# A change to a kernel

A Trainium2 kernel in raw Bass. Each change is traced through the code before it is run; then its result is given, and at the end why.

## The inputs

The reference program's inputs, by name, type and shape:

~~~text
x: float32 [16, 128, 128]
ctx_1024: float32 [16, 128, 128]
mask_BxSxS_ik0: int32 [16, 128, 128]
mask_BxSxS2_if1: int32 [16, 128, 128]
L0_xattn_sa_wq: float32 [128, 128]
L0_xattn_sa_bq: float32 [128]
L0_xattn_sa_wk: float32 [128, 128]
L0_xattn_sa_bk: float32 [128]
L0_xattn_sa_wv: float32 [128, 128]
L0_xattn_sa_bv: float32 [128]
L0_xattn_sa_wo: float32 [128, 128]
L0_xattn_sa_bo: float32 [128]
L0_xattn_ca_wq: float32 [128, 128]
L0_xattn_ca_bq: float32 [128]
L0_xattn_ca_wk: float32 [128, 128]
L0_xattn_ca_bk: float32 [128]
L0_xattn_ca_wv: float32 [128, 128]
L0_xattn_ca_bv: float32 [128]
L0_xattn_ca_wo: float32 [128, 128]
L0_xattn_ca_bo: float32 [128]
L0_xattn_r_w: float32 [128, 8]
L0_xattn_r_b: float32 [8]
L0_xattn_e_w1: float32 [8, 128, 512]
L0_xattn_e_b1: float32 [8, 512]
L0_xattn_e_w2: float32 [8, 512, 128]
L0_xattn_e_b2: float32 [8, 128]
L0_xattn_n1_g: float32 [128]
L0_xattn_n1_b: float32 [128]
L0_xattn_n2_g: float32 [128]
L0_xattn_n2_b: float32 [128]
L0_xattn_n3_g: float32 [128]
L0_xattn_n3_b: float32 [128]
L1_xattn_norm1_w: float32 [128]
L1_xattn_norm2_w: float32 [128]
L1_xattn_norm3_w: float32 [128]
L1_xattn_sa_wq: float32 [128, 128]
L1_xattn_sa_wk: float32 [128, 128]
L1_xattn_sa_wv: float32 [128, 128]
L1_xattn_sa_wo: float32 [128, 128]
L1_xattn_ca_wq: float32 [128, 128]
L1_xattn_ca_wk: float32 [128, 128]
L1_xattn_ca_wv: float32 [128, 128]
L1_xattn_ca_wo: float32 [128, 128]
L1_xattn_gate_w: float32 [8, 128]
L1_xattn_exp_w1: float32 [8, 512, 128]
L1_xattn_exp_w2: float32 [8, 128, 512]
L1_xattn_sh_w1: float32 [512, 128]
L1_xattn_sh_w2: float32 [128, 512]
~~~

## The kernel

This version passes the check below. Parts that the changes do not touch are left out, as marked.

~~~python
from contextlib import ExitStack
import concourse.bass as bass
from concourse import mybir
F32 = mybir.dt.float32
F32R = mybir.dt.float32r
BF16 = mybir.dt.bfloat16
I32 = mybir.dt.int32
ALU = mybir.AluOpType
ACT = mybir.ActivationFunctionType
AX = mybir.AxisListType
B, S, D = 16, 128, 128
H, HD = 16, 8
E0, E1, HID = 8, 9, 512
NE = 8
GB = 4
GROUPS = B // GB
T = GB * S
HC = HID // 128
HALF = H // 2
SR = 32
KR = HALF * HD + SR
LSTEPS = 2 * GB
PHASES = 4
STEPS = PHASES * LSTEPS
TURNS = GROUPS // 2
SLOTS = 4
L0_SLOTS = 11
SCALE = float(HD) ** -0.5
EPS = 1e-5
NEG = -65504.0
BIG = 1e30
ROWS = ["sa_bv", "ca_bv", "sa_bo", "ca_bo", "n1_g", "n1_b", "n2_g", "n2_b", "n3_g", "n3_b"]
COLS = ["n1_g", "n1_b", "n2_g", "n2_b", "norm1_w", "norm2_w", "norm3_w"]
class Signal:
    def __init__(self, sem, per):
        self.sem, self.per = sem, per
    def at(self, turn, k):
        return turn * self.per + k
def moe_first(m):
    return sum((E0, E1)[j // 2] for j in range(m))
def moe_pieces(l):
    n = (E0, E1)[l]
    out = [("h", 0, c) for c in range(HC)]
    for e in range(1, n):
        h, y = [("h", e, c) for c in range(HC)], [("y", e - 1, b) for b in range(GB)]
        if l == 0 and e == 2:
            out += [h[0], ("gt",), h[1], ("b2",), h[2], y[0], h[3], *y[1:]]
        else:
            out += [p for pair in zip(h, y) for p in pair]
    return out + [("y", n - 1, b) for b in range(GB)]
def moe_slots(m):
    first = SLOTS * (LSTEPS * (m + 1) + 1) + SLOTS - 1
    return first, (L0_SLOTS if m < 2 else SLOTS * (STEPS + 2) - first)
def moe_plan():
    plan = {}
    for m in range(3):
        ps = moe_pieces(m // 2)
        first, count = moe_slots(m)
        for i in range(count):
            lo, hi = (len(ps) * j // count for j in (i, i + 1))
            own = [("lg",)] * (i == 0) + [("le",)] * (i == 1) + ps[lo:hi]
            plan[first + i] = [(m, *x) for x in own]
    return plan
def two_layers(nc, x_tok, x_feat, ctx_feat, m_self, m_selfT, m_cross, m_crossT, att_w, w1_0, w2_0,
# ... lines 65 to 67 left out
    with ctx:
        def sb(name, shape, dt=F32):
            return ctx.enter_context(nc.sbuf_tensor(name, shape, dt))
        def sig(name, per):
            return Signal(ctx.enter_context(nc.semaphore(name)), per)
        WA = sb("WA", [128, 16, 128])
        W1 = [sb("W1a", [128, E0, HID]), sb("W1b", [128, E1, HID])]
        W2 = [sb("W2a", [128, E0, HC, D]), sb("W2b", [128, E1, HC, D])]
        GW = sb("GW", [128, 2, NE])
        RV = sb("RV", [128, len(ROWS) * D + NE])
        CV = sb("CV", [128, len(COLS)])
        CR = sb("CR", [128, 1])
        C64 = sb("C64", [64, 8])
        QB = sb("QB", [64, 4])
        B1 = sb("B1", [128, E0, HC])
        B2 = sb("B2", [NE, D])
        ID = sb("ID", [128, 128])
        IDB = sb("IDB", [128, 128], BF16)
        HM = sb("HM", [64, HALF])
        BEF = sb("BEF", [128, NE, NE])
        BS = sb("BS", [128, 2, D])
        EXPN = sb("EXPN", [128, 3])
        TICK = sb("TICK", [128, 3])
        Xin = sb("Xin", [128, GB, D])
        XFin = sb("XFin", [128, T])
        CF = [sb(f"CF{i}", [128, T]) for i in range(2)]
        X = [sb(f"X{i}", [128, GB, D]) for i in range(2)]
        XA = sb("XA", [128, T])
        XB = sb("XB", [128, T])
        XH = [sb(f"XH{i}", [128, T], F32R) for i in range(2)]
        XL = [sb(f"XL{i}", [128, T], F32R) for i in range(2)]
        XT = sb("XT", [128, 2, D])
        MI = sb("MI", [128, 2, GB, S], I32)
        MA = [sb(f"MA{i}", [128, 4, GB, S], BF16) for i in range(2)]
        MZ = sb("MZ", [128, 2, S])
        MF = sb("MF", [128, 2, GB, 4])
        K9 = sb("K9", [64, 2, 2, S])
        KX = [sb(f"KX{i}", [KR, H, S]) for i in range(3)]
        KB = sb("KB", [KR, H, S], BF16)
        Q9 = [sb(f"Q9{i}", [KR, 2, S]) for i in range(4)]
        QS = [sb(f"QS{i}", [KR, 2, S], BF16) for i in range(4)]
        VA = [sb(f"VA{i}", [128, H, HD + 1]) for i in range(4)]
        MX = sb("MX", [128, 2, H])
        NM = sb("NM", [128, 2, 2, SR])
        PT = sb("PT", [128, 2, 4, S])
        CA = sb("CA", [128, 2, H])
        CE = sb("CE", [128, 2, H])
        OT = sb("OT", [128, 2, 4, S])
        CW = sb("CW", [128, 2, H, HD + 1])
        OW = sb("OW", [128, H, HD + 1])
        RS = sb("RS", [128, 2, H])
        AN = sb("AN", [128, 2, D])
        AT = sb("AT", [128, 2, S])
        RR = sb("RR", [128, 2, D])
        BN = sb("BN", [128, 2, 6])
        MV = sb("MV", [128, 2, 2])
        SQ = sb("SQ", [128, D])
        SS = sb("SS", [128, 2])
        RE = sb("RE", [128, 2])
        RD = sb("RD", [128, 2])
        YN = sb("YN", [128, 2, D])
        YG = sb("YG", [128, D])
        JB = sb("JB", [128, GB, 6])
        JM = sb("JM", [128, GB, 2])
        JS = sb("JS", [128, GB])
        JE = sb("JE", [128, GB])
        JD = sb("JD", [128, 2, GB])
        JT = sb("JT", [128, GB, D])
        WH = sb("WH", [128, 2, HID], F32R)
        WL = sb("WL", [128, 2, HID], F32R)
        HT = sb("HT", [128, 2, HC, T])
        LG = sb("LG", [128, GB, NE])
        LM = sb("LM", [128, GB])
        LZ = sb("LZ", [128, GB, NE])
        LE = sb("LE", [128, GB, NE])
        GT = sb("GT", [128, GB, NE, NE])
        EQ = sb("EQ", [128, GB, NE, NE])
        RK = sb("RK", [128, GB, NE])
        GE = sb("GE", [128, GB, NE])
        GS = sb("GS", [128, GB])
        GR = sb("GR", [128, GB])
        G = sb("G", [128, GB, NE])
        GTT = JT[0:NE]
        bank = [ctx.enter_context(nc.psum_tensor(f"bank{i}", [128, 512], F32)) for i in range(8)]
        OB, TB, MB, PB = bank[2:6]
        PK, PV, PQ = PB[0:64, 0:256], PB[:, 256:384], PB[0:64, 0:256]
        S1_TWO, S2_TWO = LSTEPS + 2, LSTEPS + 1
        def s1_bank(n, g):
            return bank[(0, 7)[g % 2]] if n < S1_TWO else bank[0]
        def s2_bank(n, g):
            return bank[(1, 6)[g % 2]] if n < S2_TWO else bank[1]
        def h_bank(m, e, c):
            return bank[(6, 0, 1, 2)[c] if m == 3 else (6, 7)[c % 2] if e == 0 else 6]
        def y_bank(m, e):
            return bank[(7, 3)[e % 2]] if m == 3 else bank[7]
# ... lines 163 to 174 left out
        N, N0 = STEPS, STEPS // 2
        EX = moe_first(4)
# ... lines 177 to 251 left out
        def row(name):
            i = ROWS.index(name)
            return RV[:, i * D:(i + 1) * D]
        def col(name):
            i = COLS.index(name)
            return CV[:, i:i + 1]
        def stage(n):
            ph, s = divmod(n, LSTEPS)
            return ph // 2, ph % 2, s // GB, s % GB
        def tok(t, b):
            return t[:, b * S:(b + 1) * S]
        def q_input(n):
            l, g, a, b = stage(n)
            return tok([[XFin, XB], [XA, XB]][l][a], b)
        def kv_input(n):
            l, g, a, b = stage(n)
            return tok(CF[g] if a else [XFin, XA][l], b)
        def hidden_done(m, k):
            return (hr, HC * E0 * (m % 2) + k) if m < 2 else (hs, HC * E1 * (m % 2) + k)
        plan = moe_plan()
        def pieces(n, g):
            return plan.get(SLOTS * n + g, ())
        def ends(n):
            return [m for m in range(2) if (sum(moe_slots(m)) - 1) // SLOTS == n]
# ... lines 276 to 279 left out
        def _(sp):
# ... lines 281 to 284 left out
            def x_load(g):
                sp.dma_start(Xin[:], x_tok[:, bass.ds(g * GB, GB), :]).then_inc(x_in.sem, 16)
            def xf_load(g):
                sp.dma_start(XFin[:], x_feat[:, bass.ds(g * T, T)]).then_inc(xf_in.sem, 16)
            def c_load(g, half):
                sp.dma_start(CF[half][:], ctx_feat[:, bass.ds(g * T, T)])\
                    .then_inc(c_in[half].sem, 16)
            def m_load(g, a):
                for i, m in enumerate(((m_self, m_selfT), (m_cross, m_crossT))[a]):
                    sp.dma_start(MI[:, i], m[:, bass.ds(g * GB, GB), :]).then_inc(m_in.sem, 16)
            xf_load(0)
            for tile, src in consts:
                if src is None:
                    r = rows if tile is RV else before
                    src = bass.AP(r.tensor, 0, [[0, 128], [1, r.shape[1]]])
                    dst = tile[:] if tile is RV else tile[:].rearrange("p i j -> p (i j)")
                    sp.dma_start(dst, src).then_inc(w_in.sem, 16)
# ... lines 302 to 349 left out
        N_CONST = 11
        @block.tensor
        def _(pe):
# ... lines 353 to 356 left out
            with pe.Fori(0, TURNS) as it:
                def w_of(n):
                    l, g, a, b = stage(n)
                    return (2 * l + a) * 4
                def proj_kv(n):
                    l, g, a, b = stage(n)
                    if l == 0 and a == 0 and b == 0:
                        pe.wait_ge(xf_in.sem, xf_in.at(it, 16 * (g + 1)))
                    if l == 0 and a == 1 and b == 0:
                        pe.wait_ge(c_in[g].sem, c_in[g].at(it, 16))
                    if l == 1 and a == 0 and b == 0:
                        pe.wait_ge(jxc.sem, jxc.at(it, g + 1))
                    if n:
                        pe.wait_ge(qs.sem, qs.at(it, n))
                    w = w_of(n)
                    for h in range(2):
                        pe.matmul(PK[:, h * S:(h + 1) * S], WA[:, w + 1, h * 64:h * 64 + 64],
                                  kv_input(n), start=True, stop=True)
                    pe.matmul(PV, kv_input(n), WA[:, w + 2, :], start=True, stop=True)\
                        .then_inc(pk.sem, 1)
                def proj_q(n):
                    l, g, a, b = stage(n)
                    pe.wait_ge(va.sem, va.at(it, n + 1))
                    if n - 2 >= N0:
                        pe.wait_ge(cw.sem, cw.at(it, n - 2 - N0 + 1))
                    if a == 1:
                        pe.wait_ge(xtc.sem, xtc.at(it, n - GB + 1))
                    w = w_of(n)
                    for h in range(2):
                        mm = pe.matmul(PQ[:, h * S:(h + 1) * S], WA[:, w, h * 64:h * 64 + 64],
                                       q_input(n), start=True, stop=True)
                    mm.then_inc(pq.sem, 1)
                def scores1(n, g):
                    l, gr_, a, b = stage(n)
                    if g == 0:
                        pe.wait_ge(kb.sem, kb.at(it, n + 1))
                        pe.wait_ge(qs.sem, qs.at(it, n + 1))
                        if n == 2 * LSTEPS or n == 3 * LSTEPS:
                            pe.wait_ge(ma.sem, ma.at(it, 2 * gr_ + 2))
                    q = 4 * n + g
                    free = q if n >= S1_TWO else q - 1
                    if free > 0:
                        pe.wait_ge(mx.sem, mx.at(it, free))
                    o = s1_bank(n, g)
                    if l:
                        pe.matmul(o[:], IDB[:],
                                  MA[gr_][:, 2 * a, b:b + 1, :].broadcast_to((128, 4, S)),
                                  start=True, stop=False, skip_group_check=True)
                    pe.matmul(o[:], QS[n % 4][:, g // 2, :], KB[:, 4 * g:4 * g + 4, :],
                              start=not l, stop=True, skip_group_check=True).then_inc(s1.sem, 1)
                def shift_rows(n):
                    pe.wait_ge(nm.sem, nm.at(it, n + 1))
                    if n == 1:
                        pe.wait_ge(nmc.sem, nmc.at(it, 1))
                    if n == 2:
                        pe.wait_ge(atc.sem, atc.at(it, 1))
                    if n >= 3:
                        pe.wait_ge(xtc.sem, xtc.at(it, n - 2))
                    for h in range(2):
                        mm = pe.transpose(MB[0:SR, h * S:(h + 1) * S], NM[:, n % 2, h, :], ID[:])
                    mm.then_inc(nmt.sem, 1)
                def scores2(n, g):
                    l, gr_, a, b = stage(n)
                    q = 4 * n + g
                    if g == 0:
                        pe.wait_ge(kx.sem, kx.at(it, n + 1))
                        pe.wait_ge(nmc.sem, nmc.at(it, n + 1))
                    free = q if n >= S2_TWO else q - 1
                    if free > 0:
                        pe.wait_ge(ex.sem, ex.at(it, free))
                    o = s2_bank(n, g)
                    if l:
                        pe.matmul(o[:], IDB[:],
                                  MA[gr_][:, 2 * a + 1, b:b + 1, :].broadcast_to((128, 4, S)),
                                  start=True, stop=False, skip_group_check=True)
                    for j in range(4):
                        mm = pe.matmul(o[:, j * S:(j + 1) * S], KX[n % 3][:, 4 * g + j, :],
                                       Q9[n % 4][:, g // 2, :], start=not l, stop=True,
                                       skip_group_check=True)
                    mm.then_inc(s2.sem, 1)
                def values(n, g):
                    pe.wait_ge(ex.sem, ex.at(it, 4 * n + g + 1))
                    if g == 0:
                        pe.wait_ge(va.sem, va.at(it, n + 1))
                        if n:
                            pe.wait_ge(otc.sem, otc.at(it, n))
                    for j in range(4):
                        mm = pe.matmul(OB[32 * j:32 * j + HD + 1, g * S:(g + 1) * S],
                                       VA[n % 4][:, 4 * g + j, :], PT[:, g % 2, j, :],
                                       start=True, stop=True, skip_group_check=True)
                    mm.then_inc(av.sem, 1)
                def masked_values(n):
                    l, g, a, b = stage(n)
                    pe.wait_ge(mz.sem, mz.at(it, n - N0 + 1))
                    pe.wait_ge(va.sem, va.at(it, min(n + 3, N)))
                    pe.wait_ge(qs.sem, qs.at(it, min(n + 2, N)))
                    if n > N0:
                        pe.wait_ge(cw.sem, cw.at(it, n - N0))
                    pe.matmul(PB[:, 0:H * (HD + 1)], MZ[:, n % 2, :],
                              VA[n % 4][:].rearrange("p h d -> p (h d)"), start=True, stop=True)\
                        .then_inc(wz.sem, 1)
                def token_major(n):
                    pe.wait_ge(otc.sem, otc.at(it, n + 1))
                    if n:
                        pe.wait_ge(rr.sem, rr.at(it, n))
                    for g in range(4):
                        mm = pe.transpose(TB[:, g * 128:(g + 1) * 128], OT[:, n % 2, g, :], ID[:])
                    mm.then_inc(ott.sem, 1)
                def heads_back(n):
                    pe.wait_ge(an.sem, an.at(it, n + 1))
                    if n + 1 < N:
                        pe.wait_ge(nmc.sem, nmc.at(it, n + 2))
                    else:
                        pe.wait_ge(xtc.sem, xtc.at(it, n - 1))
                    pe.transpose(MB[:, 0:128], AN[:, n % 2, :], ID[:]).then_inc(ant.sem, 1)
                def out_proj(n):
                    pe.wait_ge(atc.sem, atc.at(it, n + 1))
                    pe.matmul(TB[:, 0:128], AT[:, n % 2, :], WA[:, w_of(n) + 3, :],
                              start=True, stop=True).then_inc(zo.sem, 1)
                def feature_major(n):
                    pe.wait_ge(yn.sem, yn.at(it, n + 1))
                    if n + 1 < N:
                        pe.wait_ge(atc.sem, atc.at(it, n + 2))
                    else:
                        pe.wait_ge(xtc.sem, xtc.at(it, n))
                    pe.transpose(MB[:, 0:128], YN[:, n % 2, :], ID[:]).then_inc(xtt.sem, 1)
                def layer_input(m):
                    pe.wait_ge(jy.sem, jy.at(it, m + 1))
                    for b in range(GB):
                        mm = pe.transpose(bank[6][:, b * 128:(b + 1) * 128], JT[:, b, :], ID[:])
                    mm.then_inc(jxt.sem, 1)
                def logits(m):
                    l, g = divmod(m, 2)
                    pe.wait_ge(xl.sem, xl.at(it, (m + 1) * GB))
                    if m == 0:
                        pe.wait_ge(mx.sem, mx.at(it, 4 * S1_TWO))
                        pe.wait_ge(ex.sem, ex.at(it, 4 * S2_TWO))
                    else:
                        pe.wait_ge(acc.sem, acc.at(it, moe_first(m)))
                    if m in (1, 2):
                        pe.wait_ge(jxc.sem, jxc.at(it, m))
                    for b in range(GB):
                        for x in (XH, XL):
                            mm = pe.matmul(bank[7][:, b * NE:(b + 1) * NE],
                                           tok(x[g], b).bitcast(F32), GW[:, l, :],
                                           start=x is XH, stop=x is XL)
                    mm.then_inc(lgt.sem, 1)
                    if m == 3:
                        pe.wait_ge(mx.sem, mx.at(it, 4 * N))
                        pe.wait_ge(ex.sem, ex.at(it, 4 * N))
                        pe.wait_ge(otc.sem, otc.at(it, N))
                        pe.wait_ge(rr.sem, rr.at(it, N))
                def hidden(m, e, c):
                    l, g = divmod(m, 2)
                    k = HC * e + c
                    back = HC if m == 3 else 2 if k <= HC else 1
                    if m < 3 and k == 1:
                        pe.wait_ge(lg.sem, lg.at(it, m + 1))
                    if k >= back:
                        sig_, at = hidden_done(m, k - back + 1)
                        pe.wait_ge(sig_.sem, sig_.at(it, at))
                    if c == 0:
                        pe.wait_ge(wl.sem, wl.at(it, moe_first(m) + e + 1))
                    slot = (moe_first(m) + e) % 2
                    for i, (w, x) in enumerate(((WH, XH), (WH, XL), (WL, XH))):
                        mm = pe.matmul(h_bank(m, e, c)[:], w[:, slot, c * 128:(c + 1) * 128],
                                       x[g][:], start=i == 0, stop=i == 2)
                    mm.then_inc(ht.sem, 1)
                def expert_out(m, e, b):
                    l, g = divmod(m, 2)
                    if b == 0:
                        sig_, at = hidden_done(m, HC * (e + 1))
                        pe.wait_ge(sig_.sem, sig_.at(it, at))
                        if e == 0:
                            pe.wait_ge(lg.sem, lg.at(it, m + 1))
                        elif e == 1 and l == 0:
                            pe.wait_ge(xb2.sem, xb2.at(it, m + 1))
                        elif m == 3 and e >= 2:
                            pe.wait_ge(acc.sem, acc.at(it, moe_first(m) + e - 1))
                        elif m < 3:
                            pe.wait_ge(acc.sem, acc.at(it, moe_first(m) + e))
                    for c in range(HC):
                        mm = pe.matmul(y_bank(m, e)[:, b * 128:(b + 1) * 128],
                                       HT[:, e % 2, c, b * 128:(b + 1) * 128],
                                       W2[l][:, e, c, :], start=(c == 0), stop=(c == HC - 1),
                                       skip_group_check=True)
                    if b == GB - 1:
                        mm.then_inc(yt.sem, 1)
                def gates_back(m):
                    pe.wait_ge(gg.sem, gg.at(it, m + 1))
                    pe.wait_ge(acc.sem, acc.at(it, moe_first(m) + 1))
                    for b in range(GB):
                        mm = pe.transpose(bank[7][0:NE, b * 128:(b + 1) * 128], G[:, b, :], ID[:])
                    mm.then_inc(gtt.sem, 1)
                def gates_b2(m):
                    pe.wait_ge(gtc.sem, gtc.at(it, m + 1))
                    for b in range(GB):
                        mm = pe.matmul(bank[7][:, b * 128:(b + 1) * 128], GTT[:, b, :], B2[:],
                                       start=True, stop=True)
                    mm.then_inc(b2t.sem, 1)
                def experts(ps):
                    for m, kind, *at in ps:
                        if kind == "lg":
                            logits(m)
                        elif kind == "h":
                            hidden(m, *at)
                        elif kind == "y":
                            expert_out(m, *at)
                        elif kind == "gt":
                            gates_back(m)
                        elif kind == "b2":
                            gates_b2(m)
                proj_kv(0)
                proj_q(0)
                proj_kv(1)
                proj_q(1)
                proj_kv(2)
                for g in range(4):
                    scores1(0, g)
                shift_rows(0)
                for n in range(N + 2):
                    on, more, last = n < N, n + 1 < N, 1 <= n <= N
                    if more:
                        scores1(n + 1, 0)
                    if on:
                        scores2(n, 0)
                    if last:
                        token_major(n - 1)
                    if more:
                        scores1(n + 1, 1)
                    experts(pieces(n, 0))
                    if on:
                        if n >= N0:
                            masked_values(n)
                        scores2(n, 1)
                        values(n, 0)
                    if last:
                        heads_back(n - 1)
                    if more:
                        scores1(n + 1, 2)
                    experts(pieces(n, 1))
                    if last:
                        out_proj(n - 1)
                    if n >= 2:
                        feature_major(n - 2)
                    if on:
                        scores2(n, 2)
                        values(n, 1)
                    if n + 2 < N:
                        proj_q(n + 2)
                    if more:
                        scores1(n + 1, 3)
                    experts(pieces(n, 2))
                    for m in ends(n - 1):
                        layer_input(m)
                    if on:
                        scores2(n, 3)
                        values(n, 2)
                    if n + 3 < N:
                        proj_kv(n + 3)
                    experts(pieces(n, 3))
                    if more:
                        shift_rows(n + 1)
                    if on:
                        values(n, 3)
                experts(alone)
                pe.wait_ge(acc.sem, acc.at(it, EX))
        @block.scalar
        def _(act):
            act.wait_ge(w_in.sem, 16 * N_CONST)
            act.wait_ge(c_zero.sem, 1)
            for a in range(2):
                for h in range(2):
                    act.activation(QB[:, 2 * a + h:2 * a + h + 1], C64[:, 4 * a + h:4 * a + h + 1],
                                   ACT.Copy, scale=SCALE).then_inc(c_qb.sem, 1)
            act.activation(CR[:], col("norm1_w"), ACT.Copy, scale=float(D) ** 0.5)\
                .then_inc(c_qb.sem, 1)
            act.wait_ge(c_qb.sem, 5)
            with act.Fori(0, TURNS) as it:
                def queries(n):
                    l, g, a, b = stage(n)
                    act.wait_ge(pq.sem, pq.at(it, n + 1))
                    if l == 0:
                        for h in range(2):
                            i = act.activation(Q9[n % 4][0:64, h, :], PQ[:, h * S:(h + 1) * S],
                                               ACT.Identity, scale=SCALE,
                                               bias=QB[:, 2 * a + h:2 * a + h + 1])
                    else:
                        i = act.activation(Q9[n % 4][0:64, :, :].rearrange("p h t -> p (h t)"), PQ,
                                           ACT.Copy, scale=SCALE)
                    i.then_inc(q9.sem, 1)
                    act.wait_ge(q9.sem, q9.at(it, n + 1))
                    act.activation(QS[n % 4][0:64, :, :], Q9[n % 4][0:64, :, :], ACT.Copy)\
                        .then_inc(qs.sem, 1)
                def exps(n, g):
                    act.wait_ge(s2.sem, s2.at(it, 4 * n + g + 1))
                    act.activation(PT[:, g % 2], s2_bank(n, g)[:], ACT.Exp).then_inc(ex.sem, 1)
                def shift_copy(n):
                    act.wait_ge(nmt.sem, nmt.at(it, n + 1))
                    act.activation(Q9[n % 4][64:96, :, :],
                                   MB[0:SR, 0:2 * S].rearrange("p (h t) -> p h t", h=2),
                                   ACT.Copy).then_inc(nmc.sem, 1)
                    if n >= N0:
                        act.wait_ge(ca.sem, ca.at(it, n - N0 + 1))
                        act.activation(CE[:, n % 2], CA[:, n % 2], ACT.Exp).then_inc(ce.sem, 1)
                def values_copy(n):
                    act.wait_ge(av.sem, av.at(it, 4 * n + 4))
                    act.activation(OT[:, n % 2].rearrange("p g t -> p (g t)"), OB[:],
                                   ACT.Copy).then_inc(otc.sem, 1)
                def heads_copy(n):
                    act.wait_ge(ant.sem, ant.at(it, n + 1))
                    act.activation(AT[:, n % 2, :], MB[:, 0:128], ACT.Copy).then_inc(atc.sem, 1)
                def norm_scale(n):
                    l, g, a, b = stage(n)
                    name = [["n1", "n2"], ["norm2", "norm3"]][l][a]
                    act.wait_ge(xtt.sem, xtt.at(it, n + 1))
                    if a == 1 and n > GB + 1:
                        act.wait_ge(xl.sem, xl.at(it, (n // LSTEPS) * GB + b - 1))
                    for dst in ((tok(XB, b),), (XT[:, n % 2], tok(XH[g], b)))[a]:
                        i = act.activation(dst, MB[:, 0:128], ACT.Identity,
                                           scale=col(name + ("_w" if l else "_g")),
                                           bias=0.0 if l else col(name + "_b"))
                    i.then_inc(xtc.sem, 1)
                def split_weights(x):
                    m = max(j for j in range(4) if moe_first(j) <= x)
                    if x == moe_first(m) and m in (0, 2):
                        act.wait_ge(moe_w[m // 2].sem, 16 * 2 * (E0, E1)[m // 2])
                    if x >= 2:
                        act.wait_ge(ht.sem, ht.at(it, HC * (x - 1)))
                    act.activation(WH[:, x % 2], W1[m // 2][:, x - moe_first(m)], ACT.Copy)\
                        .then_inc(wh.sem, 1)
                def experts(ps):
                    for m, kind, *at in ps:
                        if kind == "le":
                            act.wait_ge(lz.sem, lz.at(it, m + 1))
                            act.activation(LE[:], LZ[:], ACT.Exp).then_inc(le.sem, 1)
                        elif kind == "gt":
                            act.wait_ge(gtt.sem, gtt.at(it, m + 1))
                            act.activation(GTT[:].rearrange("p b t -> p (b t)"), bank[7][0:NE, :],
                                           ACT.Copy).then_inc(gtc.sem, 1)
                        elif kind == "h":
                            e, c = at
                            act.wait_ge(ht.sem, ht.at(it, HC * (moe_first(m) + e) + c + 1))
                            if m < 2:
                                act.activation(HT[:, e % 2, c, :], h_bank(m, e, c)[:], ACT.Relu,
                                               bias=B1[:, e, c:c + 1]).then_inc(hr.sem, 1)
                            else:
                                act.activation(HT[:, e % 2, c, :], h_bank(m, e, c)[:], ACT.Tanh,
                                               scale=0.5).then_inc(th.sem, 1)
                            if c == 0 and moe_first(m) + e + 1 < EX:
                                split_weights(moe_first(m) + e + 1)
                queries(0)
                queries(1)
                shift_copy(0)
                for n in range(N + 2):
                    if n == GB:
                        split_weights(0)
                    on, more, last = n < N, n + 1 < N, 1 <= n <= N
                    if last:
                        values_copy(n - 1)
                    if on:
                        exps(n, 0)
                    experts(pieces(n, 0))
                    if last:
                        heads_copy(n - 1)
                    if on:
                        exps(n, 1)
                    experts(pieces(n, 1))
                    if n >= 2:
                        norm_scale(n - 2)
                    if on:
                        exps(n, 2)
                    experts(pieces(n, 2))
                    for m in ends(n - 1):
                        act.wait_ge(jxt.sem, jxt.at(it, m + 1))
                        act.activation(XA[:], bank[6][:], ACT.Copy, scale=CR[:])\
                            .then_inc(jxc.sem, 1)
                    if n + 2 < N:
                        queries(n + 2)
                    if on:
                        exps(n, 3)
                    experts(pieces(n, 3))
                    if more:
                        shift_copy(n + 1)
                experts(alone)
        @block.vector
        def _(dve):
            dve.memset(NM[:], 0.0)
            dve.memset(OB[:], 0.0)
# ... lines 746 to 757 left out
            with dve.Fori(0, TURNS) as it:
# ... lines 759 to 778 left out
                def keys_bf16(n):
                    dve.wait_ge(kx.sem, kx.at(it, n + 1))
                    dve.tensor_copy(KB[0:64], KX[n % 3][0:64]).then_inc(kb.sem, 1)
                def row_max(n, g):
                    dve.wait_ge(s1.sem, s1.at(it, 4 * n + g + 1))
                    dve.tensor_reduce(MX[:, n % 2, 4 * g:4 * g + 4],
                                      s1_bank(n, g)[:].rearrange("p (j k) -> p j k", j=4),
                                      AX.X, ALU.max).then_inc(mx.sem, 1)
# ... lines 787 to 795 left out
                            .then_inc(nm.sem, 1)
                        dve.wait_ge(nm.sem, nm.at(it, n + 1))
                        dve.tensor_scalar(CA[:, n % 2].rearrange("p (a h) -> p a h", a=2), dst,
                                          NEG, 0.0, ALU.add, ALU.min).then_inc(ca.sem, 1)
                def mask_ones(n):
                    l, g, a, b = stage(n)
                    dve.tensor_scalar(MZ[:, n % 2], MA[g][:, 2 * a + 1, b], 0.0, None, ALU.is_lt)\
                        .then_inc(mz.sem, 1)
                def masked_sum(n):
                    m = n - N0
                    dve.wait_ge(wz.sem, wz.at(it, m + 1))
                    dve.wait_ge(ce.sem, ce.at(it, m + 1))
                    c = CE[:, n % 2].rearrange("p (h o) -> p h o", o=1)\
                        .broadcast_to((128, H, HD + 1))
                    dve.tensor_tensor(CW[:, n % 2],
                                      PB[:, 0:H * (HD + 1)].rearrange("p (h d) -> p h d", h=H),
                                      c, ALU.mult).then_inc(cw.sem, 1)
                def normalise(n):
                    dve.wait_ge(ott.sem, ott.at(it, n + 1))
                    o = TB[:].rearrange("p (h r) -> p h r", h=H)
                    if n >= N0:
                        m = n - N0
                        dve.wait_ge(cw.sem, cw.at(it, m + 1))
                        dve.tensor_tensor(OW[:], o[:, :, 0:HD + 1], CW[:, n % 2], ALU.add)\
                            .then_inc(ow.sem, 1)
                        dve.wait_ge(ow.sem, ow.at(it, m + 1))
                        o = OW[:]
                    dve.reciprocal(RS[:, n % 2].rearrange("p (h o) -> p h o", o=1), o[:, :, HD:HD + 1])\
                        .then_inc(rs.sem, 1)
                    dve.wait_ge(rs.sem, rs.at(it, n + 1))
                    r = RS[:, n % 2].rearrange("p (h o) -> p h o", o=1).broadcast_to((128, H, HD))
                    dve.tensor_tensor(AN[:, n % 2].rearrange("p (h d) -> p h d", h=H),
                                      o[:, :, 0:HD], r, ALU.mult).then_inc(an.sem, 1)
                def residual(n):
                    l, g, a, b = stage(n)
                    dve.wait_ge(zo.sem, zo.at(it, n + 1))
                    if l == 0:
                        if a == 0 and b == 0:
                            dve.wait_ge(x0.sem, x0.at(it, g + 1))
                        if a == 1:
                            dve.wait_ge(xg.sem, xg.at(it, n - GB + 1))
                        slot = n % 2
                        dve.tensor_tensor(RR[:, slot], TB[:, 0:128], X[g][:, b], ALU.add)\
                            .then_inc(rr.sem, 1)
                        dve.wait_ge(rr.sem, rr.at(it, n + 1))
                        dve.bn_stats(BN[:, slot], RR[:, slot]).then_inc(bns.sem, 1)
                        dve.wait_ge(bns.sem, bns.at(it, n + 1))
                        dve.tensor_copy(TICK[:, 1:2], BN[:, slot, 0:1])
                        dve.bn_aggr(MV[:, slot], BN[:, slot]).then_inc(mv.sem, 1)
                    else:
                        dve.tensor_tensor(X[g][:, b], TB[:, 0:128], X[g][:, b], ALU.add)\
                            .then_inc(rr.sem, 1)
                        dve.wait_ge(rr.sem, rr.at(it, n + 1))
                        dve.scalar_tensor_tensor(SQ[:], X[g][:, b], 1.0, X[g][:, b], ALU.mult,
                                                 ALU.mult, accum_out=SS[:, n % 2:n % 2 + 1])\
                            .then_inc(ss.sem, 1)
                def norm_out(n):
                    l, g, a, b = stage(n)
                    dve.wait_ge(rd.sem, rd.at(it, n + 1))
                    if n >= 2:
                        dve.wait_ge(xtt.sem, xtt.at(it, n - 1))
                    if l == 0:
                        dve.tensor_scalar(YN[:, n % 2], RR[:, n % 2], MV[:, n % 2, 0:1],
                                          RD[:, n % 2:n % 2 + 1], ALU.subtract, ALU.mult)\
                            .then_inc(yn.sem, 1)
                    else:
                        dve.tensor_scalar(YN[:, n % 2], X[g][:, b], RD[:, n % 2:n % 2 + 1],
                                          float(D) ** 0.5, ALU.mult, ALU.mult).then_inc(yn.sem, 1)
                def mask_floor(g):
                    for a in range(2):
                        i = dve.tensor_reduce(MF[:, a, :, 0:1].rearrange("p b o -> p (b o)"),
                                              MA[g][:, 2 * a], AX.X, ALU.min)
                    i.then_inc(mf.sem, 1)
                    dve.wait_ge(mf.sem, mf.at(it, 3 * g + 1))
                    dve.tensor_scalar(MF[:, :, :, 1], MF[:, :, :, 0], 0.0, -BIG,
                                      ALU.is_ge, ALU.mult)
                    dve.tensor_scalar(MF[:, :, :, 2], MF[:, :, :, 0], 0.0, NEG,
                                      ALU.is_lt, ALU.mult).then_inc(mf.sem, 1)
                    dve.wait_ge(mf.sem, mf.at(it, 3 * g + 2))
                    dve.tensor_tensor(MF[:, :, :, 3], MF[:, :, :, 1], MF[:, :, :, 2], ALU.add)\
                        .then_inc(mf.sem, 1)
                    dve.wait_ge(mf.sem, mf.at(it, 3 * g + 3))
                def per_batch(t):
                    return t.rearrange("p (b o) -> p b o", o=1).broadcast_to((128, GB, D))
                def junction_stats(m):
                    dve.wait_ge(acc.sem, acc.at(it, moe_first(m + 1)))
                    for b in range(GB):
                        i = dve.bn_stats(JB[:, b], X[m][:, b])
                    i.then_inc(jb.sem, 1)
                    dve.wait_ge(jb.sem, jb.at(it, m + 1))
                    dve.tensor_copy(TICK[:, 2:3], JB[:, 0, 0:1])
                    for b in range(GB):
                        i = dve.bn_aggr(JM[:, b], JB[:, b])
                    i.then_inc(jm.sem, 1)
                def junction_norm(m):
                    dve.wait_ge(jd.sem, jd.at(it, 2 * m + 1))
                    for b in range(GB):
                        i = dve.tensor_scalar(JT[:, b], X[m][:, b], JM[:, b, 0:1],
                                              JD[:, 0, b:b + 1], ALU.subtract, ALU.mult)
                    i.then_inc(jt.sem, 1)
                    dve.wait_ge(jt.sem, jt.at(it, 4 * m + 1))
                    for step, (dst, a, b, op) in enumerate((
                            (JT, JT, "n3_g", ALU.mult), (X[m], JT, "n3_b", ALU.add),
                            (JT, X[m], None, ALU.mult))):
                        b = X[m][:] if b is None else row(b).rearrange("p (o d) -> p o d", o=1)\
                            .broadcast_to((128, GB, D))
                        dve.tensor_tensor(dst[:], a[:], b, op).then_inc(jt.sem, 1)
                        dve.wait_ge(jt.sem, jt.at(it, 4 * m + step + 2))
                    dve.tensor_reduce(JS[:], JT[:], AX.X, ALU.add).then_inc(js.sem, 1)
                def junction_rms(m):
                    dve.wait_ge(jd.sem, jd.at(it, 2 * m + 2))
                    dve.wait_ge(js.sem, js.at(it, m + 1))
                    dve.tensor_tensor(JT[:], X[m][:], per_batch(JD[:, 1]), ALU.mult)\
                        .then_inc(jy.sem, 1)
                def rank(m):
                    dve.wait_ge(lgt.sem, lgt.at(it, m + 1))
                    lgp = bank[7][:, 0:GB * NE].rearrange("p (b e) -> p b e", b=GB)
                    if m < 2:
                        rb = RV[:, len(ROWS) * D:].rearrange("p (o e) -> p o e", o=1)
                        i = dve.tensor_tensor(LG[:], lgp, rb.broadcast_to((128, GB, NE)), ALU.add)
                    else:
                        i = dve.tensor_copy(LG[:], lgp)
                    i.then_inc(lg.sem, 1)
                    dve.wait_ge(lg.sem, lg.at(it, m + 1))
                    dve.tensor_reduce(LM[:], LG[:], AX.X, ALU.max).then_inc(lm.sem, 1)
                    for b in range(GB):
                        other = LG[:, b:b + 1, :].broadcast_to((128, NE, NE))
                        own = LG[:, b, :].rearrange("p (i o) -> p i o", o=1)\
                            .broadcast_to((128, NE, NE))
                        dve.tensor_tensor(GT[:, b], other, own, ALU.is_gt)
                        i = dve.tensor_tensor(EQ[:, b], other, own, ALU.is_equal)
                    i.then_inc(lgr.sem, 1)
                    dve.wait_ge(lm.sem, lm.at(it, m + 1))
                    lmb = LM[:].rearrange("p (b o) -> p b o", o=1).broadcast_to((128, GB, NE))
                    dve.tensor_tensor(LZ[:], LG[:], lmb, ALU.subtract).then_inc(lz.sem, 1)
                    dve.wait_ge(lgr.sem, lgr.at(it, 4 * m + 1))
                    bef = BEF[:].rearrange("p i j -> p (i j)").rearrange("p (o k) -> p o k", o=1)
                    eq = EQ[:].rearrange("p b i j -> p b (i j)")
                    dve.tensor_tensor(eq, eq, bef.broadcast_to((128, GB, NE * NE)), ALU.mult)\
                        .then_inc(lgr.sem, 1)
                    dve.wait_ge(lgr.sem, lgr.at(it, 4 * m + 2))
                    dve.tensor_tensor(GT[:], GT[:], EQ[:], ALU.add).then_inc(lgr.sem, 1)
                    dve.wait_ge(lgr.sem, lgr.at(it, 4 * m + 3))
                    dve.tensor_reduce(RK[:], GT[:], AX.X, ALU.add).then_inc(lgr.sem, 1)
                def gates(m):
                    dve.wait_ge(lgr.sem, lgr.at(it, 4 * m + 4))
                    dve.wait_ge(le.sem, le.at(it, m + 1))
                    dve.scalar_tensor_tensor(GE[:], RK[:], 1.5, LE[:], ALU.is_lt, ALU.mult)\
                        .then_inc(ge.sem, 1)
                    dve.wait_ge(ge.sem, ge.at(it, m + 1))
                    dve.tensor_reduce(GS[:], GE[:], AX.X, ALU.add).then_inc(gs.sem, 1)
                    dve.wait_ge(gs.sem, gs.at(it, m + 1))
                    dve.reciprocal(GR[:], GS[:]).then_inc(gr.sem, 1)
                    dve.wait_ge(gr.sem, gr.at(it, m + 1))
                    grb = GR[:].rearrange("p (b o) -> p b o", o=1).broadcast_to((128, GB, NE))
                    dve.scalar_tensor_tensor(G[:], GE[:], (1.0, 0.5)[m // 2], grb, ALU.mult,
                                             ALU.mult).then_inc(gg.sem, 1)
                def add_expert(m, e):
                    g, x = m % 2, moe_first(m) + e
                    y = y_bank(m, e)
                    dve.wait_ge(yt.sem, yt.at(it, x + 1))
                    if e == 0:
                        dve.wait_ge(gg.sem, gg.at(it, m + 1))
                        if m < 2:
                            dve.wait_ge(xg.sem, xg.at(it, (m + 1) * LSTEPS))
                    else:
                        dve.wait_ge(acc.sem, acc.at(it, x))
                    if e == NE:
                        dve.scalar_tensor_tensor(X[g][:].rearrange("p b d -> p (b d)"), y[:], 0.5,
                                                 X[g][:].rearrange("p b d -> p (b d)"), ALU.mult,
                                                 ALU.add).then_inc(acc.sem, 1)
                        return
                    for b in range(GB):
                        i = dve.scalar_tensor_tensor(
                            X[g][:, b], y[:, b * 128:(b + 1) * 128], G[:, b, e:e + 1],
                            X[g][:, b], ALU.mult, ALU.add)
                    i.then_inc(acc.sem, 1)
                def experts(ps):
                    for m, kind, *at in ps:
                        if kind == "lg":
                            rank(m)
                        elif kind == "le":
                            gates(m)
                        elif kind == "h" and m >= 2:
                            e, c = at
                            k = HC * (E1 * (m % 2) + e) + c + 1
                            dve.wait_ge(th.sem, th.at(it, k))
                            dve.scalar_tensor_tensor(HT[:, e % 2, c, :], HT[:, e % 2, c, :], 1.0,
                                                     h_bank(m, e, c)[:], ALU.add, ALU.mult)\
                                .then_inc(hs.sem, 1)
                        elif kind == "y" and at[1] == GB - 1:
                            add_expert(m, at[0])
                        elif kind == "b2":
                            dve.wait_ge(b2t.sem, b2t.at(it, m + 1))
                            dve.wait_ge(acc.sem, acc.at(it, moe_first(m) + 1))
                            x = X[m][:].rearrange("p b d -> p (b d)")
                            dve.tensor_tensor(x, bank[7][:], x, ALU.add).then_inc(xb2.sem, 1)
                            dve.wait_ge(xb2.sem, xb2.at(it, m + 1))
                keys_values(0)
                keys_values(1)
                keys_bf16(0)
                keys_values(2)
                for g in range(4):
                    row_max(0, g)
                shift(0)
                keys_bf16(1)
                for n in range(N + 2):
                    on, more, last = n < N, n + 1 < N, 1 <= n <= N
                    if more:
                        row_max(n + 1, 0)
                    if last:
                        normalise(n - 1)
                    if more:
                        row_max(n + 1, 1)
                    experts(pieces(n, 0))
                    for m in ends(n - 1):
                        junction_rms(m)
                    if N0 <= n < N:
                        masked_sum(n)
                    if n >= 2:
                        norm_out(n - 2)
                    if more:
                        row_max(n + 1, 2)
                    experts(pieces(n, 1))
                    if last:
                        residual(n - 1)
                    if more:
                        row_max(n + 1, 3)
                        if n + 1 in (2 * LSTEPS, 3 * LSTEPS):
                            grp = (n + 1) // LSTEPS % 2
                            dve.wait_ge(ma.sem, ma.at(it, 2 * grp + 2))
                            mask_floor(grp)
                        shift(n + 1)
                        if n + 1 >= N0:
                            mask_ones(n + 1)
                    experts(pieces(n, 2))
                    for m in ends(n):
                        junction_stats(m)
                    if n + 2 < N:
                        keys_bf16(n + 2)
                    if n + 3 < N:
                        keys_values(n + 3)
                    experts(pieces(n, 3))
                    for m in ends(n):
                        junction_norm(m)
                experts(alone)
        @block.gpsimd
        def _(pool):
            pool.memset(EXPN[:, 0:1], -0.5)
            pool.memset(EXPN[:, 1:2], EPS)
            pool.memset(EXPN[:, 2:3], D * EPS).then_inc(c_bs.sem, 1)
            pool.wait_ge(w_in.sem, 16 * N_CONST)
            pool.wait_ge(c_bs.sem, 3)
            with pool.Fori(0, TURNS) as it:
                def spread(n):
                    pool.wait_ge(k9.sem, k9.at(it, n + 1))
# ... lines 1052 to 1055 left out
                    pool.tensor_tensor(dst[:, :, 0, :], K9[:, n % 2],
                                       HM[:, 0:1].rearrange("p (a o) -> p a o", a=1)
                                       .broadcast_to((64, 2, S)), ALU.mult)
                    for h in range(1, HALF):
                        i = pool.tensor_scalar(dst[:, :, h, :], K9[:, n % 2], HM[:, h:h + 1], 1.0,
                                               ALU.mult, ALU.mult)
                    i.then_inc(kx.sem, 1)
                def inverse_root(src, eps, n):
                    slot = n % 2
                    pool.tensor_tensor(RE[:, slot:slot + 1], src, EXPN[:, eps:eps + 1], ALU.add)\
                        .then_inc(re.sem, 1)
                    pool.wait_ge(re.sem, re.at(it, n + 1))
                    pool.tensor_tensor(RD[:, slot:slot + 1], RE[:, slot:slot + 1], EXPN[:, 0:1],
                                       ALU.pow).then_inc(rd.sem, 1)
                def junction_root(src, eps, m, k):
                    pool.tensor_tensor(JE[:], src, EXPN[:, eps:eps + 1].broadcast_to((128, GB)),
                                       ALU.add).then_inc(je.sem, 1)
                    pool.wait_ge(je.sem, je.at(it, 2 * m + k + 1))
                    pool.tensor_tensor(JD[:, k], JE[:], EXPN[:, 0:1].broadcast_to((128, GB)),
                                       ALU.pow).then_inc(jd.sem, 1)
                def affine(n):
                    l, g, a, b = stage(n)
                    pool.wait_ge(yn.sem, yn.at(it, n + 1))
                    pool.tensor_tensor(YG[:], YN[:, n % 2], row(("n1_g", "n2_g")[a]), ALU.mult)\
                        .then_inc(yg.sem, 1)
                    pool.wait_ge(yg.sem, yg.at(it, n + 1))
                    pool.tensor_tensor(X[g][:, b], YG[:], BS[:, a], ALU.add).then_inc(xg.sem, 1)
                def low_input(n):
                    l, g, a, b = stage(n)
                    pool.wait_ge(xtc.sem, xtc.at(it, n + 1))
                    pool.tensor_tensor(tok(XL[g], b), XT[:, n % 2], tok(XH[g], b).bitcast(F32),
                                       ALU.subtract).then_inc(xl.sem, 1)
                def low_weights(x):
                    m = max(j for j in range(4) if moe_first(j) <= x)
                    pool.wait_ge(wh.sem, wh.at(it, x + 1))
                    pool.tensor_tensor(WL[:, x % 2], W1[m // 2][:, x - moe_first(m)],
                                       WH[:, x % 2].bitcast(F32), ALU.subtract)\
                        .then_inc(wl.sem, 1)
                def experts(ps):
                    for m, kind, *at in ps:
                        x = moe_first(m) + at[0] + 1 if kind == "h" and at[1] == 0 else EX
                        if x < EX:
                            low_weights(x)
                def group_masks(g, a):
                    pool.wait_ge(m_in.sem, m_in.at(it, 32 * (2 * g + a + 1)))
                    pool.tensor_tensor(TICK[:, 0:1], EXPN[:, 0:1], EXPN[:, 0:1], ALU.mult)
                    pool.tensor_scalar(MA[g][:, 2 * a:2 * a + 2].rearrange("p m b t -> p (m b t)"),
                                       MI[:].rearrange("p m b t -> p (m b t)"), 0.0, -BIG,
                                       ALU.is_equal, ALU.mult).then_inc(ma.sem, 1)
                bo = row("sa_bo").rearrange("p (o d) -> p o d", o=1).broadcast_to((128, GB, D))
                def layer0_input(g):
                    pool.wait_ge(x_in.sem, x_in.at(it, 16 * (g + 1)))
                    pool.wait_ge(out_done[g].sem, out_done[g].at(it, 16))
                    pool.tensor_tensor(X[g][:], Xin[:], bo, ALU.add).then_inc(x0.sem, 1)
# ... lines 1110 to 1146 left out
def kernel(**inputs):
# ... lines 1148 to 1169 left out
    arrays = {
# ... lines 1171 to 1187 left out
        "hmask": head, "shift_ones": ones,
        "before": np.tril(np.ones((NE, NE), np.float32), -1).reshape(1, NE * NE),
    }
    nc = bacc.Bacc("TRN2", target_bir_lowering=False, num_devices=1)
    feed, args = {}, []
    for name, v in arrays.items():
        v = c(v)
        feed[name] = v
        args.append(nc.dram_tensor(name, v.shape, mybir.dt.from_np(v.dtype),
                                   kind="ExternalInput").ap())
    out = nc.dram_tensor("out", (S, B, D), F32, kind="ExternalOutput").ap()
# ... lines 1199 to 1202 left out
~~~

## The check

Each version is built for the chip and then run in the instruction-level simulator with its race detector on. The run must end, and the outputs must be finite and agree with the reference within bounds. A version can fail by a data race, a semaphore race, a deadlock, NaN or inf, wrong values, a read of memory that it has not written, or a refusal by the build. The simulator fills memory that was never written with NaN and refuses most reads of bytes that still belong to an earlier tile.

## Change 1, to the kernel above

~~~diff
--- before.py
+++ after.py
@@ -595,12 +595,13 @@
                     if more:
                         scores1(n + 1, 2)
                     experts(pieces(n, 1))
-                    if last:
-                        out_proj(n - 1)
                     if n >= 2:
                         feature_major(n - 2)
                     if on:
                         scores2(n, 2)
+                    if last:
+                        out_proj(n - 1)
+                    if on:
                         values(n, 1)
                     if n + 2 < N:
                         proj_q(n + 2)
@@ -612,11 +613,11 @@
                     if on:
                         scores2(n, 3)
                         values(n, 2)
-                    if n + 3 < N:
-                        proj_kv(n + 3)
                     experts(pieces(n, 3))
                     if more:
                         shift_rows(n + 1)
+                    if n + 3 < N:
+                        proj_kv(n + 3)
                     if on:
                         values(n, 3)
                 experts(alone)
@@ -918,12 +919,11 @@
                     i.then_inc(lg.sem, 1)
                     dve.wait_ge(lg.sem, lg.at(it, m + 1))
                     dve.tensor_reduce(LM[:], LG[:], AX.X, ALU.max).then_inc(lm.sem, 1)
-                    for b in range(GB):
-                        other = LG[:, b:b + 1, :].broadcast_to((128, NE, NE))
-                        own = LG[:, b, :].rearrange("p (i o) -> p i o", o=1)\
-                            .broadcast_to((128, NE, NE))
-                        dve.tensor_tensor(GT[:, b], other, own, ALU.is_gt)
-                        i = dve.tensor_tensor(EQ[:, b], other, own, ALU.is_equal)
+                    shape = (128, GB, NE, NE)
+                    other = LG[:].rearrange("p b (o j) -> p b o j", o=1).broadcast_to(shape)
+                    own = LG[:].rearrange("p b (i o) -> p b i o", o=1).broadcast_to(shape)
+                    dve.tensor_tensor(GT[:], other, own, ALU.is_gt)
+                    i = dve.tensor_tensor(EQ[:], other, own, ALU.is_equal)
                     i.then_inc(lgr.sem, 1)
                     dve.wait_ge(lm.sem, lm.at(it, m + 1))
                     lmb = LM[:].rearrange("p (b o) -> p b o", o=1).broadcast_to((128, GB, NE))
~~~

### Trace

1. The diff, hunk by hunk.
 - PE loop, first hunk: `out_proj(n - 1)` moves behind `feature_major(n - 2)` and `scores2(n, 2)`, ahead of `values(n, 1)`. Touches TB, MB, AT, s2 banks; signals atc, zo, yn, xtt, ex.
 - PE loop, second hunk: `proj_kv(n + 3)` moves behind `experts(pieces(n, 3))` and `shift_rows(n + 1)`. Touches PB (PK, PV), MB; signals pk, qs, nm, jxc, lg.
 - `rank`: eight per-batch compares become two over `(128, GB, NE, NE)`. Touches LG, GT, EQ, lgr.

2. Does `feature_major(n - 2)` depend on the later `out_proj(n - 1)`? It waits yn ≥ n-1, from `norm_out(n - 2)`, which DVE issues before `residual(n - 1)`, the one that waits zo. It also waits atc ≥ n, from `heads_copy(n - 1)`, fed by `heads_back(n - 1)` earlier on PE. At n=2: yn ≥ 1, atc ≥ 2. At n=33: yn ≥ 32 and xtc ≥ 31, from `norm_scale(30)` at n=32. No wait reaches out_proj(n-1).

3. Does `scores2(n, 2)` ahead of out_proj close a loop? For n ≥ 9 it waits ex ≥ 4n+2, i.e. `exps(n, 1)`, which ACT issues before `norm_scale(n - 2)`. Nothing before it on ACT in that trip waits zo. `values(n, 1)` waits the same count. TB: out_proj waits atc, which follows `an`, so normalise has read TB; the next `token_major(n)` waits rr ≥ n. AT[(n-1)%2] is next written by heads_copy(n+1), behind a later PE transpose, and the page on TensorE states that matmuls start and complete in program order. The first hunk holds.

4. Second hunk, `shift_rows(n + 1)` before proj_kv(n+3). It waits nm ≥ n+2, from DVE `shift(n + 1)`, issued before `keys_values(n + 3)`; and xtc ≥ n-1, from norm_scale(n-2). Neither needs the moved projection. The jxc wait stays met too: proj_kv(16) sits at n=13, where `ends(12)` puts layer_input(0) ahead of it (39+11-1=49, 49//4=12).

5. Question: can the pieces of slot (n, 3) finish on PE while proj_kv(n+3) is still unissued? DVE order near the end of a trip is `keys_bf16(n + 2)`, `keys_values(n + 3)`, then `experts(pieces(n, 3))`. The body of keys_values is left out. Yet proj_kv's only signal is `pk`, PK and PV have to be evacuated by a waiter on it, and `va`, on which proj_q depends, belongs to that evacuation; so keys_values(n+3) must need pk ≥ n+4.

6. Slots by number: `moe_slots(0)` gives first = 4·(8·1+1)+3 = 39, count 11. Slot 39 = 4·9+3, so n=9, g=3. Layer 0 has 4+56+2+4 = 66 pieces, 6 per slot. Slot 39 thus holds lg, h(0,0), h(0,1), h(0,2), h(0,3), h(1,0), y(0,0).

7. PE at n=9: `logits(0)` waits mx ≥ 40 (row_max(9,3), done in trip 8), ex ≥ 36 (exps(8,3)) and xl ≥ 4, then increments lgt. `hidden(0,0,0)` follows. `hidden(0,0,1)` has k=1, m<3: `pe.wait_ge(lg.sem, lg.at(it, 1))`. lg is incremented only in `rank(0)`, which DVE runs from `experts(pieces(9, 3))`.

8. DVE at n=9 reaches `keys_values(12)` first. Projections issued by PE so far are 0 to 11, the last at n=8, so pk = 12; 13 is needed. proj_kv(12) now stands behind experts(pieces(9, 3)) on PE. PE awaits lg from DVE; DVE awaits pk from PE. In the earlier order proj_kv(12) was issued before the pieces, so DVE could pass to rank(0). No other increment of lg or pk is printed, so the cycle is on every schedule, in the first turn.

9. Third hunk: `other` is LG[b,j] with a zero step over i, `own` LG[b,i] with a zero step over j, so values equal the old ones. Each has three free dims; the page on DVE scalar operands names a tensor-tensor layout of three 3-D patterns, and the partition count is separate, so they appear to fit. GT and EQ are fully written before lgr, and the increment on the last compare stands as before, with DVE in order and the later lgr waits kept.

10. Weighing: the first hunk and the compares hold as far as printed; the moved `proj_kv(n + 3)` makes a cycle at n=9 between the lg wait in hidden(0,0,1) and the pk need of keys_values(12). The unseen body of keys_values is the remaining uncertainty. Forecast: the run stops in a deadlock.

Verdict before the run: it deadlocks (chance of passing: 4 in 100).

### Result

The version deadlocked.

~~~text
DeadlockException: Deadlock detected!
simulate(): machine quiescent with 13 timeline(s) still parked — deadlock:
  Core 0: PE waits for DVE, DVE waits for PE.
  The program has branches, so an instruction said to be still to come may never run.
  Core 0: PE is stuck at I-1115 (Matmult, kernel.py:522): lg (Sem147) is 0 and must be >= 1. DVE I-7157 (TensorTensor, kernel.py:916) would add 1, but comes 5 instructions after I-7148, where DVE is stuck; 3 more instructions would add to it.
  Core 0: DVE is stuck at I-7148 (EventSemaphore, just before kernel.py:767): pk (Sem115) is 12 and must be >= 13. PE I-183 (Matmult, kernel.py:375) adds 1 on each pass of its loop, and PE is stuck in that loop at I-1115; 31 more instructions would add to it.
  Core 0: PL is stuck at I-9220 (TensorTensor, kernel.py:1091): wh (Sem178) is 2 and must be >= 3. ACT I-5071 (Activation, kernel.py:687) adds 1 on each pass of its loop, and ACT is stuck in that loop at I-5278; 33 more instructions would add to it.
  Core 0: ACT is stuck at
~~~

## Trying a fix

Steps 7 and 8 found this: PE's lg wait (0, needs 1) and DVE's pk wait (12, needs 13) are that cycle at n=9. A repair must issue proj_kv(12) before experts(pieces(9, 3)); moving that call last also keeps shift_rows ahead of the projection.

~~~diff
--- before.py
+++ after.py
@@ -614,9 +614,9 @@
                         scores2(n, 3)
                         values(n, 2)
-                    experts(pieces(n, 3))
                     if more:
                         shift_rows(n + 1)
                     if n + 3 < N:
                         proj_kv(n + 3)
+                    experts(pieces(n, 3))
                     if on:
                         values(n, 3)
~~~

PE now raises pk to 13 before waiting for lg, so DVE can reach rank(0). The new risk is shift_rows(n + 1) ahead of the pieces: its nm comes from shift(n + 1) and its xtc from norm_scale(n - 2), both issued before those engines' slot-3 pieces. MB keeps its order of users. The left-out Pool order and a race hidden by the early stop remain smaller risks. Chance of passing: 88 in 100.

The patched version passed the check.

The passing run confirms that `proj_kv(n + 3)` ahead of `experts(pieces(n, 3))` ends the deadlock, and that `shift_rows(n + 1)` can stand ahead of both; the patched version was not run on a chip. It cures the fault but gives up placing the projection behind the pieces. Moving DVE's `keys_values(n + 3)` behind its pieces is another place, untested; by the printed order it would open the same cycle, so "must" in the try is too strong. The other two hunks passed together with the patched second hunk; they were not run alone.

## Why change 1 failed

The deciding rule comes from the code and the message: each engine issues its stream in program order, and a wait holds back everything behind it. Before the change, the projection stood ahead of the expert block on PE, as its consumer does on DVE. The kernel would hang on a chip too: the skill page on debugging hangs lists unsatisfiable semaphore waits as a cause of kernel hangs. On the chip: not run.

The trace in hindsight. The forecast was right, and step 8 decided it. Step 5 rested on the left-out body of `keys_values`; the message settles it, DVE being parked on `pk`. Step 7's "only in `rank(0)`" holds for the first count alone: `rank` adds to `lg` once for each `m`, and the message counts 3 more such instructions, all later on DVE. Step 6 says "count 11" and "6 per slot" of 66 pieces and then lists six pieces of slot 39 besides `lg`: this recounts correctly. Step 4 gives "39+11-1=49, 49//4=12" and layer_input(0) in trip 13, which holds. Step 9 only finds that the shapes "appear to fit"; the build produced a program and the patched version keeps those compares, which settles that doubt. Step 3 found no loop in the moved `scores2(n, 2)`; the patched version keeps that order and passes, which bears this out in the simulator.

To carry over. When a producer is moved behind a block of waits on one in-order engine, list the consumer engine's order too: if the consumer takes that product before it gives what the block waits for, the two engines lock, at the first trip where that wait is not already met.
